# A change to a kernel

A Trainium2 kernel in Tile for eight cores. Each change is traced through the code before it is run; then its result is given, and at the end why.

## The inputs

From the reference program:

~~~python
kernel_name = 'mk_flamingo_gated_d1_seqx_r2_3557a7'
~~~

The reference program's inputs, by name, type and shape, before any split over the cores:

~~~text
x: bfloat16 [16, 512, 512]
ctx_1024: bfloat16 [16, 512, 512]
g_xattn: bfloat16 [1]
g_ffn: bfloat16 [1]
L0_xattn_Wq: bfloat16 [512, 1024]
L0_xattn_Wk: bfloat16 [512, 1024]
L0_xattn_Wv: bfloat16 [512, 1024]
L0_xattn_Wo: bfloat16 [1024, 512]
L0_ffn_W_r: bfloat16 [512, 512]
L0_ffn_W_k: bfloat16 [512, 512]
L0_ffn_W_v: bfloat16 [512, 512]
L0_ffn_mu_r: bfloat16 [512]
L0_ffn_mu_k: bfloat16 [512]
~~~

## The kernel

This version passes the check below.

~~~python
from concourse import mybir
import concourse.bass as bass
from concourse.libnrt import PhysicalAddress, get_dma_mask_from_physical, logical_to_physical_core_id
F32 = mybir.dt.float32
BF = mybir.dt.bfloat16
I32 = mybir.dt.int32
AF = mybir.ActivationFunctionType
ALU = mybir.AluOpType
B = 2
S = 512
D = 512
H = 16
NP = 8
VW = 66
EPS = 1e-5
CLAMP = 60.0
def input_shard_spec():
    ax = ("core_a", "core_b", "hbm")
    return {"x": (ax, None, None), "ctx_1024": (ax, None, None)}
def kernel(tc, ins, outs):
    nc = tc.nc
    out = outs[0]
    x_d, c_d = ins["x"], ins["ctx_1024"]
    groups = [list(range(8))]
    with (
        tc.sbuf_pool(name="const", bufs=1) as cst,
        tc.sbuf_pool(name="work", bufs=2) as wk,
        tc.sbuf_pool(name="recv", bufs=1) as rp,
        tc.psum_pool(name="ps_s", bufs=2) as ps_s,
        tc.psum_pool(name="ps_m", bufs=2) as ps_m,
        tc.psum_pool(name="ps_o", bufs=1) as ps_o,
        tc.psum_pool(name="ps_t", bufs=1) as ps_t,
    ):
        x_sb = [cst.tile([128, 4, D], BF, name=f"x{b}") for b in range(B)]
        c_sb = [wk.tile([128, 4, D], BF, name="raw", bufs=3) for b in range(B)]
        wq = cst.tile([128, 4, 1024], BF, name="wq")
        wk_ = cst.tile([128, 4, 1024], BF, name="wk_")
        wv = cst.tile([128, 4, 1024], BF, name="wv")
        wo = cst.tile([128, 8, D], BF, name="wo")
        wfrT = cst.tile([128, 4, D], BF, name="wfrT")
        wfkT = cst.tile([128, 4, D], BF, name="wfkT")
        wfvT = cst.tile([128, 4, D], BF, name="wfvT")
        def load_act(dst, src, b, lo=0, hi=4):
            nc.sync.dma_start(out=dst[:, lo:hi, :],
                              in_=src[b].rearrange("(t p) d -> p t d", p=128)[:, lo:hi, :])
        def load_w(dst, name, lo=None, hi=None):
            src = ins[name].rearrange("(c p) n -> p c n", p=128)
            if lo is None:
                nc.sync.dma_start(out=dst[:], in_=src)
            else:
                nc.sync.dma_start(out=dst[:, :, lo:hi], in_=src[:, :, lo:hi])
        load_act(c_sb[0], c_d, 0, 0, 2)
        load_act(c_sb[0], c_d, 0, 2, 4)
        load_act(x_sb[0], x_d, 0)
        load_w(wk_, "L0_xattn_Wk", 0, 512)
        load_w(wq, "L0_xattn_Wq", 0, 512)
        load_w(wv, "L0_xattn_Wv", 0, 512)
        load_w(wk_, "L0_xattn_Wk", 512, 1024)
        load_w(wq, "L0_xattn_Wq", 512, 1024)
        load_w(wv, "L0_xattn_Wv", 512, 1024)
        mu = cst.tile([128, 2, 4], BF, name="mu")
        g_raw = cst.tile([128, 2], BF, name="g_raw")
        wfk = wk.tile([128, 4, D], BF, name="raw", bufs=3)
        load_w(wfk, "L0_ffn_W_k")
        load_act(c_sb[1], c_d, 1)
        load_act(x_sb[1], x_d, 1)
        load_w(wo, "L0_xattn_Wo")
        nc.sync.dma_start(out=mu[:, 0, :], in_=ins["L0_ffn_mu_r"].rearrange("(c p) -> p c", p=128))
        nc.sync.dma_start(out=mu[:, 1, :], in_=ins["L0_ffn_mu_k"].rearrange("(c p) -> p c", p=128))
        nc.sync.dma_start(out=g_raw[:, 0:1], in_=ins["g_xattn"][:].partition_broadcast(128))
        nc.sync.dma_start(out=g_raw[:, 1:2], in_=ins["g_ffn"][:].partition_broadcast(128))
        wfr = wk.tile([128, 4, D], BF, name="raw", bufs=3)
        load_w(wfr, "L0_ffn_W_r")
        wfv = wk.tile([128, 4, D], BF, name="raw", bufs=3)
        load_w(wfv, "L0_ffn_W_v")
        ident = cst.tile([128, 128], BF, name="ident")
        nc.gpsimd.memset(ident[:], 1.0)
        nc.gpsimd.affine_select(ident[:], ident[:], [[-1, 128]], ALU.is_equal, 0.0,
                                base=0, channel_multiplier=1)
        vaug = [cst.tile([128, 4, H, VW], BF, name=f"vaug{b}") for b in range(B)]
        nc.gpsimd.memset(vaug[0][:, :, :, 64:66], 1.0)
        band = cst.tile([128, 2, 384], BF, name="band")
        nc.gpsimd.memset(band[:], 8.0 * CLAMP)
        for lo, sgn in ((0, -1), (256, 1)):
            blk = band[:, :, lo:lo + 128]
            nc.gpsimd.affine_select(blk, blk, [[0, 2], [sgn, 128]], ALU.is_ge, -16384.0,
                                    base=0, channel_multiplier=-sgn)
        nc.gpsimd.memset(vaug[1][:, :, :, 64:66], 1.0)
        every = [rp.tile([128, 7, D], BF, name=f"every{i}") for i in range(4)]
        for e in every:
            nc.gpsimd.memset(e[:].rearrange("p r d -> p (r d)").bitcast(F32), 0.0)
        muf = cst.tile([128, 2, 4], F32, name="muf")
        mub = cst.tile([128, 4, 128], BF, name="mub")
        gt = cst.tile([128, 2], F32, name="gt")
        rcs = cst.tile([128, 32, 4], F32, name="rcs")
        def small_consts():
            nc.vector.tensor_copy(muf[:], mu[:])
            nc.gpsimd.tensor_copy(mub[:], mu[:, 1, :].unsqueeze(2).to_broadcast([128, 4, 128]))
            nc.scalar.activation(gt[:], g_raw[:], AF.Tanh)
            nc.vector.tensor_scalar(gt[:, 1:2], gt[:, 1:2], 0.5, None, ALU.mult)
        def rstd_of(eng, var, n):
            v = wk.tile([128, n], F32, name=f"nv{n}")
            eng.tensor_scalar(v[:], var, EPS, None, ALU.add)
            y = wk.tile([128, n], F32, name=f"ny{n}", bufs=4)
            yi = y[:].bitcast(I32)
            eng.tensor_scalar(yi, v[:].bitcast(I32), -0.5, float(0x5F3759DF), ALU.mult, ALU.add)
            q = wk.tile([128, n], F32, name=f"nq{n}")
            for _ in range(2):
                eng.tensor_tensor(q[:], y[:], y[:], ALU.mult)
                eng.tensor_tensor(q[:], q[:], v[:], ALU.mult)
                eng.tensor_scalar(q[:], q[:], -0.5, 1.5, ALU.mult, ALU.add)
                eng.tensor_tensor(y[:], y[:], q[:], ALU.mult)
            return y
        def transpose_block(dst, src, on_act=False):
            pt = ps_t.tile([128, 512], BF, name="pt")
            for c in range(4):
                nc.tensor.transpose(pt[:, c * 128:(c + 1) * 128], src[:, c * 128:(c + 1) * 128], ident[:])
            res = pt[:, 0:512].rearrange("p (c t) -> p c t", c=4)
            if on_act:
                nc.scalar.activation(dst, res, AF.Copy)
            else:
                nc.vector.tensor_copy(dst, res)
        def stats(mv, src):
            st = wk.tile([128, 6], F32, name="st")
            nc.vector.bn_stats(st[:], src)
            nc.vector.bn_aggr(mv, st[:])
        cT = [None] * B
        xnT = [None] * B
        def prep_c(b, ts, on_act):
            if cT[b] is None:
                cT[b] = wk.tile([128, 4, S], BF, name="cT")
            for t in ts:
                transpose_block(cT[b][:, :, t * 128:(t + 1) * 128], c_sb[b][:, t, :], on_act)
        mv4 = {}
        def prep_x_stats(b, eng):
            mv = wk.tile([128, 4, 2], F32, name="mv4")
            for t in range(4):
                stats(mv[:, t, :], x_sb[b][:, t, :])
            mv4[b] = (mv, rstd_of(eng, mv[:, :, 1], 4))
        def prep_x(b, ts):
            if xnT[b] is None:
                xnT[b] = wk.tile([128, 4, S], BF, name="xnT")
            mv, rs = mv4[b]
            for t in ts:
                xn = wk.tile([128, D], BF, name="xn", bufs=2)
                nc.vector.tensor_scalar(xn[:], x_sb[b][:, t, :], mv[:, t, 0:1], rs[:, t:t + 1],
                                        ALU.subtract, ALU.mult)
                transpose_block(xnT[b][:, :, t * 128:(t + 1) * 128], xn[:], on_act=t % 2 == 1)
        def transpose_weight(raw, dst):
            for t in range(4):
                transpose_block(dst[:, :, t * 128:(t + 1) * 128], raw[:, t, :], on_act=t % 2 == 1)
        def proj_v(b, t, n):
            pm = ps_m.tile([128, 512], F32, name="pm")
            for c in range(4):
                nc.tensor.matmul(pm[:], lhsT=cT[b][:, c, t * 128:(t + 1) * 128],
                                 rhs=wv[:, c, n * 512:(n + 1) * 512], start=c == 0, stop=c == 3)
            nc.scalar.activation(vaug[b][:, t, n * 8:(n + 1) * 8, 0:64],
                                 pm[:].rearrange("p (h d) -> p h d", h=8), AF.Copy)
        kT, qT = {}, {}
        def proj(dst, nm, w, src, b, p):
            pm = ps_m.tile([128, 512], F32, name="pm")
            for c in range(4):
                nc.tensor.matmul(pm[:], lhsT=w[:, c, p * 128:(p + 1) * 128], rhs=src[b][:, c, :],
                                 start=c == 0, stop=c == 3)
            t = wk.tile([128, S], BF, name=nm, bufs=12)
            nc.scalar.activation(t[:], pm[:], AF.Copy)
            dst[b, p] = t
        def proj_k(b, p):
            proj(kT, "kT", wk_, cT, b, p)
        def proj_q(b, p):
            proj(qT, "qT", wq, xnT, b, p)
        def kblocks(i):
            return [j for j in (i - 1, i, i + 1) if 0 <= j < 4]
        def scores(b, i, p):
            js = kblocks(i)
            w = 128 * len(js)
            k, q = kT[b, p], qT[b, p]
            sp = ps_s.tile([128, 2, 512], F32, name="sp")
            for n, j in enumerate(js):
                for h in range(2):
                    nc.tensor.matmul(sp[:, h, n * 128:(n + 1) * 128],
                                     lhsT=k[64 * h:64 * h + 64, j * 128:(j + 1) * 128],
                                     rhs=q[64 * h:64 * h + 64, i * 128:(i + 1) * 128], start=True, stop=True)
            sc = wk.tile([128, 2, 384], F32, name="sc", bufs=3)
            off = 128 if i == 0 else 0
            nc.vector.scalar_tensor_tensor(sc[:, :, 0:w], sp[:, :, 0:w], -8.0 * CLAMP,
                                           band[:, :, off:off + w], ALU.max, ALU.min)
            return sc
        def expo(b, i, p, sc):
            w = 128 * len(kblocks(i))
            PT = wk.tile([128, 2, 384], BF, name="PT", bufs=4)
            nc.scalar.activation(PT[:, :, 0:w], sc[:, :, 0:w], AF.Exp, scale=0.125)
            return PT
        ons, pos, ots = {}, {}, {}
        def attend(b, i, p, PT):
            js = kblocks(i)
            r = b * 4 + i
            if p == 0:
                ons[r] = wk.tile([128, 1024], BF, name="on", bufs=2)
            if p % 2 == 0:
                pos[r] = ps_o.tile([128, 4, 65], F32, name="po")
            po = pos[r]
            for h in range(2):
                for n, j in enumerate(js):
                    nc.tensor.matmul(po[:, 2 * (p % 2) + h, :], lhsT=PT[:, h, n * 128:(n + 1) * 128],
                                     rhs=vaug[b][:, j, 2 * p + h, 0:65],
                                     start=n == 0, stop=n == len(js) - 1)
            if p % 2:
                rc = rcs[:, r * 4 + p // 2, :].unsqueeze(2)
                nc.vector.reciprocal(rc, po[:, :, 64:65])
                g = p // 2
                nc.vector.tensor_tensor(ons[r][:, g * 256:(g + 1) * 256].rearrange("p (h d) -> p h d", h=4),
                                        po[:, :, 0:64], rc.to_broadcast([128, 4, 64]), ALU.mult)
        def flip_on(r, half):
            if half == 0:
                ots[r] = wk.tile([128, 8, 128], BF, name="ot", bufs=2)
            transpose_block(ots[r][:, 4 * half:4 * half + 4, :], ons[r][:, 512 * half:512 * half + 512])
        x1s = {}
        x2T = {}
        mixed, kss, sgs = {}, {}, {}
        def out_proj(b, t):
            r = b * 4 + t
            pm = ps_m.tile([128, 512], F32, name="pm")
            for p in range(NP):
                nc.tensor.matmul(pm[:], lhsT=ots[r][:, p, :], rhs=wo[:, p, :],
                                 start=p == 0, stop=p == NP - 1)
            pms[r] = pm
        pms, xns = {}, {}
        def norm2(b, t):
            r = b * 4 + t
            x1 = wk.tile([128, D], F32, name="x1", bufs=3)
            nc.vector.scalar_tensor_tensor(x1[:], pms.pop(r)[:], gt[:, 0:1], x_sb[b][:, t, :], ALU.mult, ALU.add)
            x1s[r] = x1
            st = wk.tile([128, 6], F32, name="st")
            nc.vector.bn_stats(st[:], x1[:])
            mv = wk.tile([128, 2], F32, name="mv1", bufs=4)
            nc.vector.bn_aggr(mv[:], st[:])
            rs = rstd_of(nc.gpsimd, mv[:, 1:2], 1)
            nb = wk.tile([128, 1], F32, name="nb", bufs=4)
            nc.gpsimd.tensor_tensor(nb[:], mv[:, 0:1], rs[:], ALU.mult)
            nc.gpsimd.tensor_scalar(nb[:], nb[:], -1.0, None, ALU.mult)
            xns[r] = (rs, nb)
        def apply2(b, t):
            r = b * 4 + t
            rs, nb = xns[r]
            xn = wk.tile([128, D], BF, name="xn", bufs=2)
            nc.scalar.activation(xn[:], x1s[r][:], AF.Identity, bias=nb[:], scale=rs[:])
            xns[r] = xn
        def turn(b, t):
            r = b * 4 + t
            x2 = wk.tile([128, 4, 130], BF, name="x2T", bufs=3)
            if t == 0:
                nc.gpsimd.memset(x2[:, :, 0:2], 0.0)
            else:
                nc.gpsimd.tensor_copy(x2[:, :, 0:2], x2T[r - 1][:, :, 128:130])
            transpose_block(x2[:, :, 2:130], xns.pop(r)[:], on_act=True)
            x2T[r] = x2
        def mix(b, t):
            r = b * 4 + t
            cur = x2T[r][:, :, 2:130]
            prv = x2T[r][:, :, 1:129]
            df = wk.tile([128, 4, 128], BF, name="df", bufs=2)
            nc.vector.tensor_tensor(df[:], cur, prv, ALU.subtract)
            xr = wk.tile([128, 4, 128], BF, name="xr", bufs=2)
            xk = wk.tile([128, 4, 128], BF, name="xk", bufs=2)
            nc.vector.tensor_tensor(xk[:], df[:], mub[:], ALU.mult)
            nc.vector.tensor_tensor(xk[:], xk[:], prv, ALU.add)
            for c in range(4):
                nc.gpsimd.tensor_scalar(xr[:, c, :], df[:, c, :], muf[:, 0, c:c + 1], None, ALU.mult)
            nc.gpsimd.tensor_tensor(xr[:], xr[:], prv, ALU.add)
            mixed[r] = (xr, xk)
        def ffn_k(b, t):
            xr, xk = mixed[b * 4 + t]
            pk = ps_m.tile([128, 512], F32, name="pm")
            for n in range(4):
                for c in range(4):
                    nc.tensor.matmul(pk[:, n * 128:(n + 1) * 128], lhsT=wfkT[:, c, n * 128:(n + 1) * 128],
                                     rhs=xk[:, c, :], start=c == 0, stop=c == 3)
            ka = wk.tile([128, 512], F32, name="ka", bufs=1)
            nc.scalar.activation(ka[:], pk[:], AF.Relu)
            ks = wk.tile([128, 512], BF, name="ks")
            nc.scalar.activation(ks[:], ka[:], AF.Square)
            kss[b * 4 + t] = ks
        def ffn_r(b, t):
            xr, xk = mixed[b * 4 + t]
            pr = ps_m.tile([128, 512], F32, name="pm")
            for c in range(4):
                nc.tensor.matmul(pr[:], lhsT=xr[:, c, :], rhs=wfrT[:, c, :], start=c == 0, stop=c == 3)
            sg = wk.tile([128, D], F32, name="sg")
            nc.scalar.activation(sg[:], pr[:], AF.Tanh, scale=0.5)
            sgs[b * 4 + t] = sg
        def ffn_v(b, t):
            ks = kss.pop(b * 4 + t)
            pv = ps_m.tile([128, 512], F32, name="pm")
            for c in range(4):
                nc.tensor.matmul(pv[:], lhsT=ks[:, c * 128:(c + 1) * 128], rhs=wfvT[:, c, :], start=c == 0, stop=c == 3)
            pms[b * 4 + t] = pv
        def finish(b, t):
            sg, pv = sgs.pop(b * 4 + t), pms.pop(b * 4 + t)
            nc.vector.scalar_tensor_tensor(sg[:], sg[:], 1.0, pv[:], ALU.add, ALU.mult)
            y = wk.tile([128, D], BF, name="y")
            nc.vector.scalar_tensor_tensor(y[:], sg[:], gt[:, 1:2], x1s[b * 4 + t][:], ALU.mult, ALU.add)
            return y
        outv = out.rearrange("(r b) s d -> b s r d", r=8)
        def gather(cc, b, t, y):
            rows = slice(t * 128, (t + 1) * 128)
            nc.sync.dma_start(out=outv[b, rows, 0, :], in_=y[:])
            for arm in tc.SwitchCoreId([mybir.EngineType.Pool], n=256):
                first = arm.logical - arm.logical % 8
                phys = [logical_to_physical_core_id(first + r, arm.node_id_4, trn_type="TRN2") for r in range(8)]
                masks = [get_dma_mask_from_physical(p, phys[0]) for p in phys]
                r = arm.logical % 8
                if r:
                    to = PhysicalAddress.from_phys(phys[0])
                    cc.remote_dma(every[t][:, r - 1, :], y[:], remote_sem=cc.sems[t], pid=to.pnc,
                                  routing_id=to.rid, dma_engine_mask=masks[r])
                else:
                    if t == 0:
                        cc.wait_entry_barrier(synchronizes=[e[:] for e in every])
                    inc = sum(bin(m).count("1") for m in masks[1:])
                    cc.wait_inc(cc.sems[t], inc, acquire=[every[t][:]])
            nc.sync.dma_start(out=outv[b, rows, 1:8, :], in_=every[t][:])
        def gathers():
            for b in range(B):
                with tc.collective(replica_groups=groups, shared_outs=[e[:] for e in every], sems=4,
                                   stream=f"post{b}") as cc:
                    for t in range(4):
                        yield
                        gather(cc, b, t, finish(b, t))
            yield
        gath = gathers()
        next(gath)
        NU = 64
        units = [(r // 4, r % 4, p) for r in range(8) for p in range(NP)]
        A, Z = {}, {}
        def put(where, n, *fs):
            where.setdefault(n, []).extend(fs)
        L = lambda f, *a: (lambda: f(*a))
        for p in range(1, NP):
            put(Z, p - 1, L(proj_k, 0, p), L(proj_q, 0, p))
        put(Z, 0, L(proj_v, 0, 0, 0))
        put(Z, 1, L(proj_v, 0, 1, 0))
        put(Z, 3, L(proj_v, 0, 0, 1))
        put(Z, 4, L(proj_v, 0, 1, 1))
        put(Z, 5, small_consts, L(prep_x_stats, 1, nc.gpsimd))
        for k, f in enumerate((L(proj_v, 0, 2, 0), L(prep_c, 1, (0, 1), True), L(prep_x, 1, (0,)),
                               L(proj_v, 0, 2, 1), L(prep_c, 1, (2, 3), True), L(transpose_weight, wfk, wfkT),
                               L(proj_v, 0, 3, 0), L(transpose_weight, wfr, wfrT), L(proj_v, 0, 3, 1),
                               L(transpose_weight, wfv, wfvT), L(prep_x, 1, (1,)), L(prep_x, 1, (2,)),
                               L(prep_x, 1, (3,)))):
            put(Z, 7 + k, f)
        for p in range(NP):
            put(Z, 21 + 2 * p, L(proj_k, 1, p))
            put(Z, 22 + 2 * p, L(proj_q, 1, p))
        put(Z, 31, L(proj_v, 1, 0, 0))
        put(Z, 32, L(proj_v, 1, 1, 0))
        put(Z, 36, L(proj_v, 1, 0, 1))
        put(Z, 37, L(proj_v, 1, 1, 1))
        put(Z, 39, L(proj_v, 1, 2, 0))
        put(Z, 41, L(proj_v, 1, 2, 1))
        put(Z, 46, L(proj_v, 1, 3, 0))
        put(Z, 48, L(proj_v, 1, 3, 1))
        for r in range(8):
            b, t = r // 4, r % 4
            n = 8 * r
            for off, f in ((6, L(flip_on, r, 0)), (10, L(flip_on, r, 1)), (11, L(out_proj, b, t)),
                           (12, L(norm2, b, t)), (13, L(apply2, b, t)), (14, L(turn, b, t)),
                           (15, L(mix, b, t)), (16, L(ffn_k, b, t)), (17, L(ffn_r, b, t)),
                           (18, L(ffn_v, b, t)), (19, lambda: next(gath))):
                put(A, n + off, f)
        E = mybir.EngineType
        with tc.manual_schedule(engines={E.PE, E.Activation, E.DVE, E.Pool}):
            prep_c(0, range(4), True)
            prep_x_stats(0, nc.vector)
            proj_k(0, 0)
            prep_x(0, range(4))
            proj_q(0, 0)
            scs, PTs = {}, {}
            for n in range(max(A) + 1):
                if 1 <= n <= NU:
                    PTs[n - 1] = expo(*units[n - 1], scs.pop(n - 1))
                if n < NU:
                    scs[n] = scores(*units[n])
                for f in A.get(n, ()):
                    f()
                if 2 <= n < NU + 2:
                    attend(*units[n - 2], PTs.pop(n - 2))
                for f in Z.get(n, ()):
                    f()
~~~

## The check

Each version is built for the chip and then run in the instruction-level simulator with its race detector on. The run must end, and the outputs must be finite and agree with the reference within bounds. A version can fail by a data race, a semaphore race, a deadlock, NaN or inf, wrong values, a read of memory that it has not written, or a refusal by the build. The simulator fills memory that was never written with NaN and refuses most reads of bytes that still belong to an earlier tile. Tile gives a tile its slot at its first write; tiles of one tag take their slots in the order in which the code first writes them, while other ready work may be reordered; a deadlock over slots is found when the kernel is built. The race detector takes semaphore waits and drains, with what follows from them, as order. Queue order serves between TensorE's matmuls and transposes, except in the row-tile case below; on another engine it does not order a compute instruction's write after an earlier compute instruction's read, whatever the distance. It also counts as data races, when nothing orders them, two engines on one PSUM bank and 32-partition quadrant, reads included; two matmuls from different row tiles of one tiling mode into one bank and quadrant; and two Pool instructions in which different Q7 cores both read or both write the same 16 partitions, the cores being counted from each operand's start partition. A wait on an engine's compute instruction covers its earlier compute instructions. Most reads of SBUF or PSUM bytes last written under another tensor's name are refused, padding included.

## Change 1, to the kernel above

~~~diff
--- before.py
+++ after.py
@@ -51,7 +51,8 @@
                 nc.sync.dma_start(out=dst[:, :, lo:hi], in_=src[:, :, lo:hi])
         load_act(c_sb[0], c_d, 0, 0, 2)
         load_act(c_sb[0], c_d, 0, 2, 4)
-        load_act(x_sb[0], x_d, 0)
+        load_act(x_sb[0], x_d, 0, 0, 2)
+        load_act(x_sb[0], x_d, 0, 2, 4)
         load_w(wk_, "L0_xattn_Wk", 0, 512)
         load_w(wq, "L0_xattn_Wq", 0, 512)
         load_w(wv, "L0_xattn_Wv", 0, 512)
@@ -89,28 +90,28 @@
         every = [rp.tile([128, 7, D], BF, name=f"every{i}") for i in range(4)]
         for e in every:
             nc.gpsimd.memset(e[:].rearrange("p r d -> p (r d)").bitcast(F32), 0.0)
-        muf = cst.tile([128, 2, 4], F32, name="muf")
-        mub = cst.tile([128, 4, 128], BF, name="mub")
+        mub = cst.tile([128, 2, 4, 128], BF, name="mub")
         gt = cst.tile([128, 2], F32, name="gt")
         rcs = cst.tile([128, 32, 4], F32, name="rcs")
         def small_consts():
-            nc.vector.tensor_copy(muf[:], mu[:])
-            nc.gpsimd.tensor_copy(mub[:], mu[:, 1, :].unsqueeze(2).to_broadcast([128, 4, 128]))
+            nc.gpsimd.tensor_copy(mub[:], mu[:].unsqueeze(3).to_broadcast([128, 2, 4, 128]))
             nc.scalar.activation(gt[:], g_raw[:], AF.Tanh)
             nc.vector.tensor_scalar(gt[:, 1:2], gt[:, 1:2], 0.5, None, ALU.mult)
-        def rstd_of(eng, var, n):
-            v = wk.tile([128, n], F32, name=f"nv{n}")
-            eng.tensor_scalar(v[:], var, EPS, None, ALU.add)
+        def rstd_guess(var, n):
+            v = wk.tile([128, n], F32, name=f"nv{n}", bufs=3)
+            nc.vector.tensor_scalar(v[:], var, EPS, None, ALU.add)
             y = wk.tile([128, n], F32, name=f"ny{n}", bufs=4)
-            yi = y[:].bitcast(I32)
-            eng.tensor_scalar(yi, v[:].bitcast(I32), -0.5, float(0x5F3759DF), ALU.mult, ALU.add)
+            nc.vector.tensor_scalar(y[:].bitcast(I32), v[:].bitcast(I32), -0.5, float(0x5F3759DF), ALU.mult, ALU.add)
+            return v, y
+        def rstd_step(v, y, n):
             q = wk.tile([128, n], F32, name=f"nq{n}")
-            for _ in range(2):
-                eng.tensor_tensor(q[:], y[:], y[:], ALU.mult)
-                eng.tensor_tensor(q[:], q[:], v[:], ALU.mult)
-                eng.tensor_scalar(q[:], q[:], -0.5, 1.5, ALU.mult, ALU.add)
-                eng.tensor_tensor(y[:], y[:], q[:], ALU.mult)
-            return y
+            if n == 1:
+                nc.vector.scalar_tensor_tensor(q[:], y[:], y[:], v[:], ALU.mult, ALU.mult)
+            else:
+                nc.vector.tensor_tensor(q[:], y[:], y[:], ALU.mult)
+                nc.vector.tensor_tensor(q[:], q[:], v[:], ALU.mult)
+            nc.vector.tensor_scalar(q[:], q[:], -0.5, 1.5, ALU.mult, ALU.add)
+            nc.vector.tensor_tensor(y[:], y[:], q[:], ALU.mult)
         def transpose_block(dst, src, on_act=False):
             pt = ps_t.tile([128, 512], BF, name="pt")
             for c in range(4):
@@ -126,29 +127,48 @@
             nc.vector.bn_aggr(mv, st[:])
         cT = [None] * B
         xnT = [None] * B
-        def prep_c(b, ts, on_act):
+        def flip_many(dst, srcs, pt, act, dve):
+            for k, src in enumerate(srcs):
+                for c in range(4):
+                    o = k * 512 + c * 128
+                    nc.tensor.transpose(pt[:, o:o + 128], src[:, c * 128:(c + 1) * 128], ident[:])
+            res = pt.rearrange("p (t c q) -> p t c q", t=len(srcs), c=4)
+            out = dst.rearrange("p c (t q) -> p t c q", t=len(srcs))
+            for t in range(len(srcs)):
+                if t < act:
+                    nc.scalar.activation(out[:, t], res[:, t], AF.Copy)
+                else:
+                    nc.vector.tensor_copy(out[:, t], res[:, t])
+        def flip_pair(dst, srcs, act):
+            pt = ps_m.tile([128, 512], F32, name="pm")[:].bitcast(BF)
+            flip_many(dst, srcs, pt, act, 2 - act)
+        def prep_c(b, t):
             if cT[b] is None:
                 cT[b] = wk.tile([128, 4, S], BF, name="cT")
+            flip_pair(cT[b][:, :, t * 128:t * 128 + 256], [c_sb[b][:, t + k, :] for k in range(2)], 2)
+        mv4 = {}
+        def prep_x_stats(b, ts):
+            if b not in mv4:
+                mv4[b] = wk.tile([128, 4, 2], F32, name="mv4")
             for t in ts:
-                transpose_block(cT[b][:, :, t * 128:(t + 1) * 128], c_sb[b][:, t, :], on_act)
-        mv4 = {}
-        def prep_x_stats(b, eng):
-            mv = wk.tile([128, 4, 2], F32, name="mv4")
-            for t in range(4):
-                stats(mv[:, t, :], x_sb[b][:, t, :])
-            mv4[b] = (mv, rstd_of(eng, mv[:, :, 1], 4))
-        def prep_x(b, ts):
+                stats(mv4[b][:, t, :], x_sb[b][:, t, :])
+        def prep_x_rstd(b):
+            mv = mv4[b]
+            v, y = rstd_guess(mv[:, :, 1], 4)
+            rstd_step(v, y, 4)
+            rstd_step(v, y, 4)
+            mv4[b] = (mv, y)
+        def prep_x(b, t, act=1):
             if xnT[b] is None:
                 xnT[b] = wk.tile([128, 4, S], BF, name="xnT")
             mv, rs = mv4[b]
-            for t in ts:
-                xn = wk.tile([128, D], BF, name="xn", bufs=2)
-                nc.vector.tensor_scalar(xn[:], x_sb[b][:, t, :], mv[:, t, 0:1], rs[:, t:t + 1],
+            xn = wk.tile([128, 2, D], BF, name="xn2")
+            for k in range(2):
+                nc.vector.tensor_scalar(xn[:, k, :], x_sb[b][:, t + k, :], mv[:, t + k, 0:1], rs[:, t + k:t + k + 1],
                                         ALU.subtract, ALU.mult)
-                transpose_block(xnT[b][:, :, t * 128:(t + 1) * 128], xn[:], on_act=t % 2 == 1)
-        def transpose_weight(raw, dst):
-            for t in range(4):
-                transpose_block(dst[:, :, t * 128:(t + 1) * 128], raw[:, t, :], on_act=t % 2 == 1)
+            flip_pair(xnT[b][:, :, t * 128:t * 128 + 256], [xn[:, k, :] for k in range(2)], act)
+        def transpose_weight(raw, dst, t):
+            flip_pair(dst[:, :, t * 128:t * 128 + 256], [raw[:, t + k, :] for k in range(2)], 1)
         def proj_v(b, t, n):
             pm = ps_m.tile([128, 512], F32, name="pm")
             for c in range(4):
@@ -235,11 +255,20 @@
             nc.vector.bn_stats(st[:], x1[:])
             mv = wk.tile([128, 2], F32, name="mv1", bufs=4)
             nc.vector.bn_aggr(mv[:], st[:])
-            rs = rstd_of(nc.gpsimd, mv[:, 1:2], 1)
+            xns[r] = mv
+        def norm2b(b, t):
+            r = b * 4 + t
+            mv = xns[r]
+            v, y = rstd_guess(mv[:, 1:2], 1)
+            rstd_step(v, y, 1)
+            xns[r] = (mv, v, y)
+        def norm2c(b, t):
+            r = b * 4 + t
+            mv, v, y = xns[r]
+            rstd_step(v, y, 1)
             nb = wk.tile([128, 1], F32, name="nb", bufs=4)
-            nc.gpsimd.tensor_tensor(nb[:], mv[:, 0:1], rs[:], ALU.mult)
-            nc.gpsimd.tensor_scalar(nb[:], nb[:], -1.0, None, ALU.mult)
-            xns[r] = (rs, nb)
+            nc.vector.scalar_tensor_tensor(nb[:], mv[:, 0:1], -1.0, y[:], ALU.mult, ALU.mult)
+            xns[r] = (y, nb)
         def apply2(b, t):
             r = b * 4 + t
             rs, nb = xns[r]
@@ -248,11 +277,11 @@
             xns[r] = xn
         def turn(b, t):
             r = b * 4 + t
-            x2 = wk.tile([128, 4, 130], BF, name="x2T", bufs=3)
+            x2 = wk.tile([128, 4, 130], BF, name="x2T", bufs=2)
             if t == 0:
                 nc.gpsimd.memset(x2[:, :, 0:2], 0.0)
             else:
-                nc.gpsimd.tensor_copy(x2[:, :, 0:2], x2T[r - 1][:, :, 128:130])
+                nc.vector.tensor_copy(x2[:, :, 0:2], x2T[r - 1][:, :, 128:130])
             transpose_block(x2[:, :, 2:130], xns.pop(r)[:], on_act=True)
             x2T[r] = x2
         def mix(b, t):
@@ -263,10 +292,9 @@
             nc.vector.tensor_tensor(df[:], cur, prv, ALU.subtract)
             xr = wk.tile([128, 4, 128], BF, name="xr", bufs=2)
             xk = wk.tile([128, 4, 128], BF, name="xk", bufs=2)
-            nc.vector.tensor_tensor(xk[:], df[:], mub[:], ALU.mult)
+            nc.vector.tensor_tensor(xk[:], df[:], mub[:, 1], ALU.mult)
             nc.vector.tensor_tensor(xk[:], xk[:], prv, ALU.add)
-            for c in range(4):
-                nc.gpsimd.tensor_scalar(xr[:, c, :], df[:, c, :], muf[:, 0, c:c + 1], None, ALU.mult)
+            nc.gpsimd.tensor_tensor(xr[:], df[:], mub[:, 0], ALU.mult)
             nc.gpsimd.tensor_tensor(xr[:], xr[:], prv, ALU.add)
             mixed[r] = (xr, xk)
         def ffn_k(b, t):
@@ -322,10 +350,12 @@
             nc.sync.dma_start(out=outv[b, rows, 1:8, :], in_=every[t][:])
         def gathers():
             for b in range(B):
+                yield
                 with tc.collective(replica_groups=groups, shared_outs=[e[:] for e in every], sems=4,
                                    stream=f"post{b}") as cc:
                     for t in range(4):
-                        yield
+                        if t:
+                            yield
                         gather(cc, b, t, finish(b, t))
             yield
         gath = gathers()
@@ -337,18 +367,23 @@
             where.setdefault(n, []).extend(fs)
         L = lambda f, *a: (lambda: f(*a))
         for p in range(1, NP):
-            put(Z, p - 1, L(proj_k, 0, p), L(proj_q, 0, p))
+            put(Z, p - 1, L(proj_q, 0, p))
+        for p in range(4, NP):
+            put(Z, p - 2, L(proj_k, 0, p))
         put(Z, 0, L(proj_v, 0, 0, 0))
         put(Z, 1, L(proj_v, 0, 1, 0))
-        put(Z, 3, L(proj_v, 0, 0, 1))
-        put(Z, 4, L(proj_v, 0, 1, 1))
-        put(Z, 5, small_consts, L(prep_x_stats, 1, nc.gpsimd))
-        for k, f in enumerate((L(proj_v, 0, 2, 0), L(prep_c, 1, (0, 1), True), L(prep_x, 1, (0,)),
-                               L(proj_v, 0, 2, 1), L(prep_c, 1, (2, 3), True), L(transpose_weight, wfk, wfkT),
-                               L(proj_v, 0, 3, 0), L(transpose_weight, wfr, wfrT), L(proj_v, 0, 3, 1),
-                               L(transpose_weight, wfv, wfvT), L(prep_x, 1, (1,)), L(prep_x, 1, (2,)),
-                               L(prep_x, 1, (3,)))):
+        put(Z, 4, L(proj_v, 0, 0, 1))
+        put(Z, 5, L(proj_v, 0, 1, 1))
+        put(A, 4, L(prep_x_stats, 1, (0, 1)))
+        put(A, 5, L(prep_x_stats, 1, (2, 3)))
+        put(A, 6, small_consts, L(prep_x_rstd, 1))
+        for k, f in enumerate((L(proj_v, 0, 2, 0), L(prep_c, 1, 0), L(prep_x, 1, 0), L(proj_v, 0, 2, 1),
+                               L(prep_c, 1, 2), L(transpose_weight, wfk, wfkT, 0), L(proj_v, 0, 3, 0),
+                               L(transpose_weight, wfk, wfkT, 2), L(proj_v, 0, 3, 1),
+                               L(transpose_weight, wfr, wfrT, 0), L(transpose_weight, wfr, wfrT, 2),
+                               L(transpose_weight, wfv, wfvT, 0), L(prep_x, 1, 2))):
             put(Z, 7 + k, f)
+        put(A, 17, L(transpose_weight, wfv, wfvT, 2))
         for p in range(NP):
             put(Z, 21 + 2 * p, L(proj_k, 1, p))
             put(Z, 22 + 2 * p, L(proj_q, 1, p))
@@ -362,18 +397,26 @@
         put(Z, 48, L(proj_v, 1, 3, 1))
         for r in range(8):
             b, t = r // 4, r % 4
-            n = 8 * r
-            for off, f in ((6, L(flip_on, r, 0)), (10, L(flip_on, r, 1)), (11, L(out_proj, b, t)),
-                           (12, L(norm2, b, t)), (13, L(apply2, b, t)), (14, L(turn, b, t)),
-                           (15, L(mix, b, t)), (16, L(ffn_k, b, t)), (17, L(ffn_r, b, t)),
-                           (18, L(ffn_v, b, t)), (19, lambda: next(gath))):
-                put(A, n + off, f)
+            for w, off, f in ((A, 6, L(flip_on, r, 0)), (A, 10, L(flip_on, r, 1)), (A, 11, L(out_proj, b, t)),
+                              (A, 12, L(norm2, b, t)), (A, 13, L(norm2b, b, t)), (A, 14, L(norm2c, b, t)),
+                              (A, 15, L(apply2, b, t)), (Z, 15, L(turn, b, t)),
+                              (A, 16, L(mix, b, t)), (A, 17, L(ffn_k, b, t)), (Z, 17, L(ffn_r, b, t)),
+                              (Z, 18, L(ffn_v, b, t))):
+                put(w, 8 * r + off, f)
+            A.setdefault(8 * r + 19, []).insert(0, lambda: next(gath))
         E = mybir.EngineType
         with tc.manual_schedule(engines={E.PE, E.Activation, E.DVE, E.Pool}):
-            prep_c(0, range(4), True)
-            prep_x_stats(0, nc.vector)
-            proj_k(0, 0)
-            prep_x(0, range(4))
+            cT[0] = wk.tile([128, 4, S], BF, name="cT")
+            pt = ps_s.tile([128, 2, 512], F32, name="sp")[:].rearrange("p a b -> p (a b)").bitcast(BF)
+            for t in (0, 2):
+                flip_many(cT[0][:, :, t * 128:t * 128 + 256], [c_sb[0][:, t + k, :] for k in range(2)],
+                          pt[:, t * 512:t * 512 + 1024], 2, 0)
+            prep_x_stats(0, range(4))
+            prep_x_rstd(0)
+            for p in range(4):
+                proj_k(0, p)
+            prep_x(0, 0)
+            prep_x(0, 2)
             proj_q(0, 0)
             scs, PTs = {}, {}
             for n in range(max(A) + 1):
~~~

### Trace

1. Hunks in order.
 - `x_sb[0]` loads in two DMAs.
 - `muf` goes; `mub` becomes [128,2,4,128], filled by one Pool copy.
 - `rstd_of` splits into `rstd_guess` and `rstd_step` on Vector; `nv` gets bufs=3.
 - `flip_many` and `flip_pair` transpose two blocks into one `pm` slot. `prep_c`, `prep_x` and `transpose_weight` use them; tag `xn2` is new.
 - `norm2` splits into `norm2`, `norm2b`, `norm2c`; `nb` moves to Vector.
 - `x2T` goes from 3 to 2 bufs, and its two-column copy moves to Vector.
 - `mix` uses `mub[:, 0]` and `mub[:, 1]`.
 - `gathers` yields before entering each collective.
 - The A and Z tables move; the prelude borrows an `sp` tile.

2. Loads and `mub`. Slices 0:2 and 2:4 of `load_act` cover all four blocks of `x_sb[0]`. `mu[:].unsqueeze(3).to_broadcast([128, 2, 4, 128])` reads the bytes that both `mu` DMAs wrote. Output and input have the same shape, are in SBUF, and start at partition 0, so each Q7 core keeps its own 16 partitions. The copy is at A[6]; the first `mix` is at n=16. No read of `muf` remains.

3. Reciprocal root. For n=1, `scalar_tensor_tensor(q[:], y[:], y[:], v[:], ALU.mult, ALU.mult)` gives y·y·v, with the scalar a [128,1] pointer. Then 1.5−0.5q multiplies y, as before. The n=4 path keeps two `tensor_tensor` instructions. Two steps are still run: `norm2b` does one and `norm2c` the other. `nb` is (mean·−1)·y. The Trainium skill's VectorE page says that the `DRAIN` after every DVE op does not make a same-engine read-after-write safe, so a wait or an explicit drain is needed there; Tile generates the waits from tracked accesses. All operands start at partition 0.

4. `flip_pair` operands. A `pm` slot is 512 fp32 = 2048 B, which is 1024 bf16 and one bank. Offsets `k * 512 + c * 128` run 0..896 plus 128, ending at 1024. Outputs are bf16 from bf16 inputs, unit step and even length, so each transposed element lands where it is addressed. `"p (t c q) -> p t c q"` matches the write order; the destination `"p c (t q) -> p t c q"` puts block t at column t·128 of each c. The values are right.

5. Do Scalar and Vector collide on that bank? With act=1, `nc.scalar.activation(out[:, t], ...)` reads the first 1024 B and `nc.vector.tensor_copy` the second, in the same bank and quadrants. The Trainium skill's PSUM page says even read against read collides. Both reads are of one tile, and Tile's bank tracker serializes any same-bank pair of two engines within a tensor. The bitcast is a view of that tile, so the pair is ordered. The next tile in the slot waits for the release, which depends on all accessors.

6. Prelude `sp`. [128,2,512] F32 flattened and bitcast is 2048 bf16 over two banks. t=0 takes 0:1024, t=2 takes 1024:2048; every transpose stays in one bank. Both are read by Scalar only. It is one of two `sp` slots and is released before `scores` needs it again.

7. Can `pm` (2 slots) deadlock? Held tiles matter: `out_proj` from A[8r+11] to `norm2` at A[8r+12], and `ffn_v` from Z[8r+18] to `finish` at A[8r+19].
 - Between the first pair, Z[8r+11] allocates at most one: Z[11] `prep_c(1,2)`, Z[19] `prep_x(1,2)`, Z[27] and Z[35] one `proj_k`, Z[43] onward none. One further slot serves even if slots rotate.
 - For the second pair, Z[18] holds `transpose_weight(wfv,0)` first, then `ffn_v`; Z[26] and Z[34] hold `proj_q` first. Then `insert(0, lambda: next(gath))` runs `finish` ahead of `out_proj(r+1)` at A[8r+19], so Vector frees the slot first.
 - Other uses are evacuated in the same function by instructions that follow at once.
 No cycle.

8. Weights before use. `wfkT` halves: Z[12], Z[14]; `ffn_k(0)` at A[17]. `wfrT`: Z[16], Z[17], listed ahead of `ffn_r(0)` in Z[17]. `wfvT`: second half at A[17], first half at Z[18] ahead of `ffn_v(0)`. Tag `raw` is written in the order c0, wfk, c1, wfr, wfv over 3 slots: wfr needs c0 (prelude), wfv needs wfk or c1 (Z[14] or Z[11]). The first read of wfv is A[17], after either release, and the sync queue's next DMA is the n=19 store. No cycle.

9. Attention operands. `kT(0,0..3)` come in the prelude, p=4..7 at Z[2..5]; `scores` reads p at n=p. `qT(0,p)` is at Z[p−1]. `kT(1,4)` at Z[29] reuses `kT(0,0)`, last read at n=24; `kT(1,7)` at Z[35] reuses p=3, read at n=27. `vaug[0]` t=0,1 upper heads at Z[4], Z[5], first read by `attend` for unit 4 at n=6. t=2 lower and upper at Z[7], Z[10], read at n=10, n=14; t=3 at Z[13], Z[15], read at n=18, n=22. For b=1: stats A[4], A[5], root A[6], `cT` at Z[8], Z[11], `xnT` at Z[9], Z[19], then `proj_k` at Z[21] and `proj_q` at Z[22].

10. Tail chain. r=0: norm2 A[12], norm2b 13, norm2c 14, apply2 15, turn Z[15], mix A[16], ffn_k A[17], ffn_r Z[17], ffn_v Z[18], finish A[19]. `x1` is last read at 8r+19 and its bufs=3 is ample. Does two `x2T` slots break r=2? It replaces r=0, whose last readers are `mix(0)` at 16 and the Vector copy of `turn(1)` at Z[23]; `turn(2)` is at Z[31]. At r=7 the copy reads r=6, still live. For t=0 the Pool memset writes columns 0:2.

11. Collectives. `next(gath)` before the loop stops at the new outer yield. n=19 enters post0 and does t=0; n=27, 35, 43 do t=1..3; n=43 then leaves and stops before post1. n=51..75 do b=1, and the final yield ends it. Eight calls match eight r. Entry now directly precedes the gather on each core, in the same order on all, and `wait_entry_barrier` still comes at t=0. Later ready signals only delay the senders and, at its `wait_entry_barrier`, the root. `sems=4` and the increments are unchanged. The library's internals are not printed.

12. Space, padded to 32 B. const: x 8192, q/k/v 24576, wo 8192, three T 12288, vaug 16896, ident 256, band 1536, mub 2048, rcs 512, small 96: 74592. recv: 28672. work: raw 12288, cT and xnT 16384, kT and qT 24576, xn2 4096, xn 2048, sc 9216, PT 6144, on and ot 8192, x1 6144, x2T 2112, df/xr/xk 6144, ka, ks and y 6144, sg 4096, small 960: 108544. Total 211808 against about 208 KiB (about 212,800), leaving about 1,000. It fits by that figure, though tightly. PSUM is 4+2+1+1 = 8 banks.

13. Forecast: no fault found. The riskiest new access is the shared-bank read by Scalar and Vector in `flip_many`, closed by both naming one `pm` tile that Tile serializes per bank. What doubt remains is the narrow SBUF margin and the collective now being entered inside the schedule.

Verdict before the run: it passes the check (chance of passing: 82 in 100).

### Result

The version passed the check.

## Why change 1 passed

A near version deadlocked:

~~~text
concourse.bass_interp.DeadlockException: Deadlock detected!
Tile pm_993 (needed by I-994, InstMatmult from kernel.py::134) is waiting for a slot of tag 'pm' (without tag= or offset=, a tile's tag is its name) of pool 'ps_m' (bufs=2); all of that tag's slots are held by pm_968, pm_973.
If the tiles on a line above must be live at the same time, raise bufs= for their tag or give some of them another tag.
Core 0, ins I-995, InstMatmult from kernel.py::134 deadlocked waiting for instruction I-994, InstMatmult from kernel.py::134 to start in instruction I-995
[cut]
~~~

From that version to this one:

~~~diff
--- before.py
+++ after.py
@@ -401,7 +401,8 @@
                               (A, 12, L(norm2, b, t)), (A, 13, L(norm2b, b, t)), (A, 14, L(norm2c, b, t)),
                               (A, 15, L(apply2, b, t)), (Z, 15, L(turn, b, t)),
-                              (A, 16, L(mix, b, t)), (Z, 17, L(ffn_k, b, t)), (A, 18, L(ffn_r, b, t)),
-                              (A, 19, L(ffn_v, b, t)), (A, 20, lambda: next(gath))):
+                              (A, 16, L(mix, b, t)), (A, 17, L(ffn_k, b, t)), (Z, 17, L(ffn_r, b, t)),
+                              (Z, 18, L(ffn_v, b, t))):
                 put(w, 8 * r + off, f)
+            A.setdefault(8 * r + 19, []).insert(0, lambda: next(gath))
         E = mybir.EngineType
         with tc.manual_schedule(engines={E.PE, E.Activation, E.DVE, E.Pool}):
~~~

The change was most likely to break on `pm`, a tag with `bufs=2` that `flip_pair`, the projections and the FFN share. A tile's slot returns only after its last reader, and the pinned order of `tc.manual_schedule` can put that reader behind the instruction that waits for the slot; the message reports a wait for such a slot while both are held.

In the near version A[19] ran `ffn_v(0,0)` and then `out_proj(0,1)`, whose readers, `finish` and `norm2`, both stood at A[20]. Between them Z[19] runs `prep_x(1, 2)`, which asks for a third `pm`. Its Vector copy precedes `finish` and `norm2`, so neither slot could come free. The message has a transpose (`InstMatmult`) waiting while `pm_968` and `pm_973` hold both slots; likely these are the `ffn_v` and `out_proj` tiles.

Here `ffn_v` moves to `(Z, 18, L(ffn_v, b, t))` and `A.setdefault(8 * r + 19, []).insert(0, lambda: next(gath))` puts `finish(b, t)` before the next `out_proj`. So at Z[19] only the `out_proj` tile is held and the second slot serves `prep_x`. Z[27] and Z[35], with one `proj_k` each, fit the same way.

On a chip. No chip run of this version is shown, and a pass in the simulator leaves that open.

The trace in hindsight. The forecast was right, and by the real cause: step 7 decided it, pairing `out_proj` with `norm2` and `ffn_v` with `finish`, and noting that `finish` runs ahead of the next `out_proj`.



The result settles, for the build and simulator, both doubts that step 13 left: the tiles counted in step 12 fit, though the exact margin is not shown, and the collective may be entered inside the schedule. Step 11 rested partly on library code that is not printed.

To carry over. When a change moves stages of a pinned schedule that share a two-slot PSUM tag, list for each tile the step that allocates it and the step that last reads it, and count the tiles held whenever another allocation of that tag falls between.
